# A change to a kernel

A Trainium2 kernel in raw Bass. Each change is traced through the code before it is run; then its result is given, and at the end why.

## The inputs

From the reference program:

~~~python
kernel_name = 'mk_gnn_ffn_d2_gnn_r8_52bdd5'
~~~

The reference program's inputs, by name, type and shape:

~~~text
x: float32 [6250, 256]
src: int32 [200000]
dst: int32 [200000]
edge_type_8: int32 [200000]
L0_gnn_weight: float32 [8, 256, 256]
L0_gnn_h_bias: float32 [256]
L0_gnn_loop_weight: float32 [256, 256]
L0_ffn_W_gat: float32 [256, 16]
L0_ffn_att_src: float32 [4, 4]
L0_ffn_att_dst: float32 [4, 4]
L0_ffn_b_gat: float32 [16]
L0_ffn_ln_gamma: float32 [16]
L0_ffn_ln_beta: float32 [16]
L0_ffn_W1: float32 [4, 256, 512]
L0_ffn_b1: float32 [4, 512]
L0_ffn_W2: float32 [4, 512, 256]
L0_ffn_b2: float32 [4, 256]
L0_ffn_edge_index: int32 [2, 131072]
L1_gnn_W_self: float32 [256, 256]
L1_gnn_W_neigh: float32 [256, 256]
L1_ffn_W_fx: float32 [256, 512]
L1_ffn_b_fx: float32 [512]
L1_ffn_W_x: float32 [256, 512]
L1_ffn_b_x: float32 [512]
L1_ffn_W_slice: float32 [64, 64]
L1_ffn_b_slice: float32 [64]
L1_ffn_W_q: float32 [64, 64]
L1_ffn_W_k: float32 [64, 64]
L1_ffn_W_v: float32 [64, 64]
L1_ffn_W_out: float32 [512, 256]
L1_ffn_b_out: float32 [256]
L1_ffn_temperature: float32 [1, 8, 1, 1]
~~~

## The kernel

This version passes the check below. Parts that the changes do not touch are left out, as marked.

~~~python
from contextlib import ExitStack
import concourse.bass as bass
from concourse import mybir
F32 = mybir.dt.float32
I32 = mybir.dt.int32
BF16 = mybir.dt.bfloat16
F16 = mybir.dt.float16
F32R = mybir.dt.float32r
ALU = mybir.AluOpType
ACT = mybir.ActivationFunctionType
AX_X = mybir.AxisListType.X
P = 128
D = 256
KH = D // P
N = 6250
NW = -(-N // P)
# ... lines 17 to 21 left out
GROUP = 8
BODY = 16
RING = 24
NT = -(-E // (P * BODY)) * BODY
NG = NT // GROUP
# ... lines 27 to 39 left out
GE = 131072
GT = GE // P
# ... lines 42 to 44 left out
GITEMS = -(-(GT + NW) // TURN) * TURN
GROUND = -(-GITEMS // P)
GSPACE = 8192
MAIN = -(-(GT * N * N // (GSPACE * GSPACE) + NW // 2 + 10) // TURN) * TURN
# ... lines 49 to 62 left out
DLOWS = (DENSE << LOGD) // (GROUP * P)
# ... lines 64 to 69 left out
ACCW = D + 1
# ... lines 71 to 82 left out
def wait_if(eng, sem, value):
    if not isinstance(value, int) or value > 0:
        eng.wait_ge(sem, value)
class Named:
    pass
class Phase(ExitStack):
# ... lines 89 to 91 left out
    def semaphore(self, name):
# ... lines 93 to 106 left out
        self.eng, self.sem, self.n = eng, sem, 0
# ... lines 108 to 112 left out
def front(nc, b, m):
    STATED = 7
    with Phase(nc) as ctx:
# ... lines 116 to 149 left out
        rows = sb("c_rows", [GROWS, 2, GROUP * P], I32)
        inside = sb("c_inside", [GROWS, 2, GROUP * P])
# ... lines 152 to 184 left out
        def _(eng):
# ... lines 186 to 188 left out
            g.did(eng.iota(b.ramp[:, :], pattern=[[1, 2 * P]], base=0, channel_multiplier=0,
# ... lines 190 to 204 left out
            g.did(eng.memset(b.accs[:, :, D:ACCW], 0.0))
# ... lines 206 to 231 left out
        def _(eng):
# ... lines 233 to 268 left out
            place = lambda x, rows: x[:, :].unsqueeze(2).broadcast_to([rows, 2, rows])
            one = lambda rows: b.ident[0:rows, 0:rows].unsqueeze(1).broadcast_to([rows, 2, rows])
# ... lines 271 to 292 left out
            by_group = lambda t: t.rearrange("p (g t) -> p g t", t=GROUP)
# ... lines 294 to 299 left out
            p.did(eng.tensor_reduce(widest[:, 0:1], across[0:1, 1, :, EARLY // GROUP // 2:GROWS], mybir.AxisListType.XY, ALU.max))
# ... lines 301 to 303 left out
            p.did(eng.tensor_tensor(by_early(ediff[:, :]), by_early(edsti[:, 0:EARLY]),
                                    ebasis[:, :].unsqueeze(2).broadcast_to([P, EGROUPS, EGROUP]), ALU.subtract))
            p.did(eng.tensor_tensor(by_group(b.edst[:, :]), by_group(edsti[:, :]),
                                    basis[:, :].unsqueeze(2).broadcast_to([P, NG, GROUP]), ALU.subtract))
# ... lines 308 to 370 left out
TALLIED = GT // GROUP
# ... lines 372 to 377 left out
def relation_table(nc, b, m):
# ... lines 379 to 384 left out
    RING = 8
# ... lines 386 to 391 left out
    with Phase(nc) as ctx:
# ... lines 393 to 405 left out
        ring = sb("r_ring", [P, RING, ACCW])
        onehot = [sb(f"r_onehot{s}", [P, P]) for s in range(RING)]
# ... lines 408 to 425 left out
        cleared = sem("r_cleared")
        gathered = [sem(f"r_gathered{s}") for s in range(RING)]
# ... lines 428 to 436 left out
        def _(eng):
# ... lines 438 to 452 left out
            eng.dma_start(b.sorted[0:GT, :].rearrange("(p q) e -> p (q e)", p=P), keys[flipped_from(TABLE_FLIPS)][:, :].bitcast(I32)).then_inc(kept, 16)
            eng.dma_start(b.sorted[GT:GT + 1, :], guard[:, :]).then_inc(kept, 16)
# ... lines 455 to 458 left out
        def _(eng):
            eng.iota(digits[:, 0, :], pattern=[[1, P]], base=0, channel_multiplier=0).then_inc(numbered, 1)
            eng.iota(odd[:, 0:1], pattern=[[0, 1]], base=0, channel_multiplier=1).then_inc(numbered, 1)
            eng.memset(ring[:, :, D:ACCW], 1.0).then_inc(numbered, 1)
            eng.wait_ge(numbered, 3)
            eng.wait_ge(b.written, 16 * RUNS)
            eng.sem_inc(cleared, 1)
            for t in range(EARLY):
                if t >= RING:
                    eng.wait_ge(summed, t - RING + 1)
                    eng.sem_inc(cleared, 1)
                eng.indirect_dma_start(ring[:, t % RING, 0:D], None, m["rows1"], bass.IndirectOffsetOnAxis(
                    ap=b.esrc[:, t:t + 1], axis=0)).then_inc(gathered[t % RING], 16)
        @block.vector
        def _(eng):
            v = Chain(eng, sorting)
            order = Sorted(v)
            def sort():
# ... lines 477 to 502 left out
                v.did(eng.tensor_copy(b.high[:, :], ends[:, 1, :]))
# ... lines 504 to 534 left out
                for k in range(LOGF + 1, LOGE + 1):
# ... lines 536 to 546 left out
                    for side in range(2):
                        eng.wait_ge(flipdone, 2 * across + side + 1)
                        v.did(eng.tensor_tensor(
                            into[:, side * BANK:(side + 1) * BANK].rearrange("f (b p) -> f b p", p=P),
                            flipped[side][:, :].rearrange("f (b p) -> f b p", p=P),
                            change[:, k - LOGF - 1, :].unsqueeze(1).broadcast_to([P, SIDE, P]), ALU.mult))
# ... lines 553 to 579 left out
            def add(g):
# ... lines 581 to 583 left out
                for side, mask in ((0, b.ewithin), (1, b.ebeyond)):
# ... lines 585 to 588 left out
                    eng.scalar_tensor_tensor(count, sums[g % 2][:, D:ACCW], mask[:, g:g + 1], count,
# ... lines 590 to 599 left out
            for t in range(EARLY):
                if t % 2 == 0:
                    wait_if(eng, summed, t - RING + 1)
                    eng.tensor_scalar(onehot[t % RING][:, :], b.ramp[:, 0:P], b.edst[:, t:t + 1], None,
                                      ALU.is_equal).then_inc(matched[0], 1)
# ... lines 605 to 613 left out
        def _(eng):
# ... lines 615 to 636 left out
            def gather_sum(t):
# ... lines 638 to 641 left out
                eng.wait_ge(gathered[t % RING], 16 * (t // RING + 1))
                eng.matmul(sums[g % 2][:, 0:ACCW], onehot[t % RING][:, :], ring[:, t % RING, :],
# ... lines 644 to 665 left out
        def _(eng):
# ... lines 667 to 681 left out
            def match(t):
                n = t // 2
                wait_if(eng, matched[1], n - 1)
                eng.activation(away[n % 2][:, :], b.ramp[:, 0:P], ACT.Abs, bias=b.edst[:, t:t + 1], scale=-1.0).then_inc(parted, 1)
                wait_if(eng, summed, t - RING + 1)
                eng.wait_ge(parted, n + 1)
                eng.activation(onehot[t % RING][:, :], away[n % 2][:, :], ACT.Relu, bias=b.ones[:, 0:1],
                               scale=-1.0).then_inc(matched[1], 1)
            copy(0)
            for w in range(NW):
                if w + 1 < NW:
                    copy(w + 1)
                for c in range(OUTS):
                    evacuate(w, c)
                    for t in tiles_at(step_of(w, c), RING - 1):
# ... lines 697 to 708 left out
def relation_sums(nc, b, m, table):
    ONEHOTS = 12
    RING = 19
    SIGNS = 12
    LEAD = 8
    HIGHS = 3
    CAT = ACCW + 7
# ... lines 716 to 718 left out
    GROUPS = TILES // GROUP
# ... lines 720 to 723 left out
    bias_at = [TILES // 2 + GROUP * j for j in range(RUNS)]
    adds = lambda g: 2 * g + min(g, TALLIED)
# ... lines 726 to 728 left out
    with Phase(nc) as ctx:
        sem = lambda name: ctx.semaphore(name)
        sb = lambda name, shape, dt=F32: ctx.enter_context(nc.sbuf_tensor(name, shape, dt))
        ring = sb("e1_ring", [P, RING, ACCW])
# ... lines 733 to 744 left out
        hot = [sb(f"k_hot{s}", [P, GROUP, NW], BF16) for s in range(HIGHS)]
# ... lines 746 to 753 left out
        high = sb("d_high", [P, DLOWS], I32)
# ... lines 755 to 764 left out
        highed = sem("k_highed")
        tallied = sem("k_tallied")
# ... lines 767 to 775 left out
        cleared = sem("e1_cleared")
        gathered = [sem(f"e1_gathered{s}") for s in range(RING)]
        matched = sem("e1_matched")
        summed = sem("e1_summed")
# ... lines 780 to 809 left out
        def _(eng):
# ... lines 811 to 813 left out
                               ACT.Copy).then_inc(halved, 1)
            def pairs():
                yield
                yield
                slot, side = 2, 0
                for k in range(1, LOGF):
                    for j in range(k - 1, -1, -1):
                        eng.wait_ge(stepped, slot)
                        pair(side, 1 << j)
                        slot, side = slot + 1, 1 - side
                        yield
                slot, side = slot + 1, 1 - side
                yield
                for j in range(LOGF - 1, -1, -1):
                    eng.wait_ge(stepped, slot)
                    pair(side, 1 << j)
                    slot, side = slot + 1, 1 - side
                    yield
                n = 0
                for k in range(LOGF + 1, LOGD + 1):
                    for _ in range(1 - slot % 2, 2):
                        slot += 1
                        yield
                    n += 1
                    slot, side = slot + 1, 1
                    yield
                    for j in range(k - 1, 6, -1):
                        eng.wait_ge(stepped, slot)
                        pair(side, 1 << (j - LOGF) if j >= LOGF else P << (j - 7))
                        slot, side = slot + 1, 1 - side
                        yield
                    for _ in range(1 - slot % 2, 2):
                        slot += 1
                        yield
                    n += 1
                    side = 0
                    for j in range(6, -1, -1):
                        eng.wait_ge(answered, n) if j == 6 else eng.wait_ge(stepped, slot)
                        pair(side, 1 << j)
                        slot, side = slot + 1, 1 - side
                        yield
            def sign_of(t):
                wait_if(eng, tallied, t - SIGNS + 1)
                eng.activation(sign[t % SIGNS][:, :], b.ramp[:, 0:P], ACT.Sign, bias=b.low[:, t:t + 1],
                               scale=1.0).then_inc(signed, 1)
            ready = 0
            for n, _ in enumerate(pairs()):
                while ready < min(GT, slot_at(n) + LEAD):
                    sign_of(ready)
                    ready += 1
            while ready < GT:
                sign_of(ready)
                ready += 1
        @block.gpsimd
        def _(eng):
            eng.memset(ring[:, :, D:ACCW], 1.0).then_inc(counted, 1)
            eng.iota(digits[:, 0, :], pattern=[[1, P]], base=0, channel_multiplier=0).then_inc(numbered, 1)
            eng.iota(odd[:, 0:1], pattern=[[0, 1]], base=0, channel_multiplier=1).then_inc(numbered, 1)
# ... lines 872 to 878 stand in the diff
        def _(eng):
            v = Chain(eng, ordered)
            def compare(side, out, reach, rising):
                runs = "p (a u b o c) -> p a u b o c"
                cut = lambda x: x[:, :].rearrange(runs, u=2, b=rising, o=2, c=reach)
                above = half[:, :].rearrange("p (a u b c) -> p a u b c", u=2, b=rising, c=reach)
                for u in range(2):
                    one, two = cut(keys[side])[:, :, u, :, 0, :], above[:, :, u, :, :]
                    v.did(eng.tensor_tensor(cut(out)[:, :, u, :, u, :], one, two, ALU.min))
                    v.did(eng.tensor_tensor(cut(out)[:, :, u, :, 1 - u, :], one, two, ALU.max))
            def rise(side, out, reach):
                cut = lambda x: x[:, :].rearrange("p (a o c) -> p a o c", o=2, c=reach)
                above = half[:, :].rearrange("p (a c) -> p a c", c=reach)
                v.did(eng.tensor_tensor(cut(out)[:, :, 0, :], cut(keys[side])[:, :, 0, :], above, ALU.min))
                v.did(eng.tensor_tensor(cut(out)[:, :, 1, :], cut(keys[side])[:, :, 0, :], above, ALU.max))
            def sort():
                eng.wait_ge(keyed, 32)
                eng.wait_ge(numbered, 2)
                v.did(eng.tensor_scalar(target[:, :], target[:, :], float(NOWHERE), None, ALU.min))
                v.did(eng.tensor_scalar(source[:, :], source[:, :], 13, KEYBIT, ALU.logical_shift_left, ALU.bitwise_or))
                v.did(eng.tensor_scalar(odd[:, 1:2], odd[:, 0:1], 1, None, ALU.bitwise_and))
                v.did(eng.tensor_scalar(digits[:, 1, :], digits[:, 0, :], DPARTS - 1, None, ALU.bitwise_and))
                v.settled()
                v.did(eng.tensor_scalar(oddsign[:, :], odd[:, 1:2], -2.0, 1.0, ALU.mult, ALU.add))
                v.did(eng.tensor_scalar(digits[:, 2, :], digits[:, 1, :], 1, None, ALU.logical_shift_right))
                eng.sem_inc(stepped, 1)
                yield
                v.settled()
                v.did(eng.tensor_tensor(keys[0][:, :].bitcast(I32), source[:, :], target[:, :], ALU.bitwise_or))
                v.did(eng.tensor_tensor(digits[:, 3, :], digits[:, 1, :], digits[:, 2, :], ALU.bitwise_xor))
                v.settled()
                for n in range(LOGD - LOGF):
                    v.did(eng.tensor_scalar(digits[:, n % 2, :], digits[:, 3, :], n, 1, ALU.logical_shift_right, ALU.bitwise_and))
                    v.settled()
                    v.did(eng.tensor_scalar(change[:, n, :], digits[:, n % 2, :], -2.0, 1.0, ALU.mult, ALU.add))
                v.settled()
                eng.sem_inc(stepped, 1)
                yield
                slot, side, pairs = 2, 0, 0
                for k in range(1, LOGF):
                    for j in range(k - 1, -1, -1):
                        pairs += 1
                        eng.wait_ge(halved, pairs)
                        compare(side, keys[1 - side], 1 << j, 1 << (k - 1 - j))
                        v.settled()
                        eng.sem_inc(stepped, 1)
                        slot, side = slot + 1, 1 - side
                        yield
                v.did(eng.tensor_scalar(keys[1 - side][:, :], keys[side][:, :], oddsign[:, 0:1], None, ALU.mult))
                v.settled()
                eng.sem_inc(stepped, 1)
                slot, side = slot + 1, 1 - side
                yield
                for j in range(LOGF - 1, -1, -1):
                    pairs += 1
# ... lines 934 to 940 left out
                for k in range(LOGF + 1, LOGD + 1):
# ... lines 942 to 949 left out
                    v.did(eng.tensor_tensor(
                        keys[1][:, :].rearrange("f (b p) -> f b p", p=P),
                        keys[0][:, :].rearrange("f (b p) -> f b p", p=P),
                        change[:, k - LOGF - 1, :].unsqueeze(1).broadcast_to([P, BLOCKS, P]), ALU.mult))
# ... lines 954 to 1014 left out
                v.did(eng.tensor_tensor(by_group(near[:, :]), by_group(held[:, :]),
                                        first[:, :].rearrange("p (u q) -> p u q", q=P).unsqueeze(2).broadcast_to(
# ... lines 1017 to 1022 left out
                v.did(eng.tensor_tensor(high[:, :], b.lows[:, :], b.spans[:, :], ALU.add))
                by_block = lambda x: x[:, :].rearrange("p (i g) -> p i g", i=DENSE)
                v.did(eng.tensor_reduce(lowest[:, :], by_block(b.lows), AX_X, ALU.min))
                v.settled()
                v.did(eng.tensor_reduce(highest[:, :], by_block(high), AX_X, ALU.max))
                v.did(eng.tensor_scalar(window[:, :], lowest[:, :], 7, None, ALU.arith_shift_right))
                yield
                v.settled()
                v.did(eng.tensor_tensor(over[:, :], highest[:, :], lowest[:, :], ALU.subtract))
                for i in range(DENSE):
                    v.did(eng.tensor_scalar(window[:, i:i + 1], window[:, i:i + 1], float(NW - DWINDOWS[i]), None, ALU.min))
                yield
                v.settled()
                v.did(eng.scalar_tensor_tensor(sides[:, 1, :], window[:, :], -float(P), lowest[:, :], ALU.mult, ALU.add))
                for i in range(DENSE):
                    v.did(eng.tensor_scalar(over[:, i:i + 1], over[:, i:i + 1], float(DWINDOWS[i] * P), None, ALU.is_ge))
                v.did(eng.tensor_scalar(worst[:, 0:1], worst[:, 0:1], float(P), None, ALU.is_ge))
                v.settled()
                v.did(eng.tensor_reduce(worst[:, 1:2], over[:, :], AX_X, ALU.max))
                v.did(eng.tensor_scalar(sides[:, 0, :], sides[:, 1, :], b.partition[:, 0:1], None, ALU.is_le))
                v.settled()
                v.did(eng.tensor_scalar(sides[:, 1, :], sides[:, 0, :], -1.0, 1.0, ALU.mult, ALU.add))
                v.did(eng.tensor_tensor(worst[:, 2:3], worst[:, 0:1], worst[:, 1:2], ALU.max))
                v.settled()
                v.did(eng.tensor_scalar(worst[:, 0:1], worst[:, 2:3], -float(NP + NOWHERE), None, ALU.mult))
                v.settled()
                v.did(eng.tensor_scalar(origin[:, :], window[:, :], float(P), worst[:, 0:1], ALU.mult, ALU.add))
                yield
                v.settled()
                spread = lambda x: x[:, :].rearrange("p (c i q) -> p c i q", c=BLOCKS, q=DPARTS)[:, :, 0:DENSE, :]
                v.did(eng.tensor_tensor(spread(held), spread(target),
                                        origin[:, :].unsqueeze(1).unsqueeze(3).broadcast_to([P, BLOCKS, DENSE, DPARTS]),
                                        ALU.subtract))
                v.settled()
                yield
                around = spread(target.bitcast(F32))
                for i in range(DENSE):
                    v.did(eng.tensor_scalar(around[:, :, i, :], spread(held)[:, :, i, :], float(DWINDOWS[i] * P),
                                            -float(DWINDOWS[i] * P), ALU.is_ge, ALU.mult))
                v.settled()
                v.did(eng.tensor_tensor(spread(held), spread(held), around, ALU.add))
                v.settled()
                eng.sem_inc(known, 1)
                yield
            joined = Chain(eng, merged)
            def add(g):
                n = EARLY // GROUP + g
                w = eng.value_load(b.wbase[0:1, n:n + 1], min_val=0, max_val=NW - 1)
                eng.wait_ge(summed, (g + 1) * GROUP)
                wait_if(eng, added, adds(g))
                if joined.n:
                    joined.settled()
                for side, mask in ((0, b.within), (1, b.beyond)):
                    window = b.accs[:, bass.ds(w + side, 1), :].rearrange("p a c -> p (a c)")
                    eng.scalar_tensor_tensor(window, sums[g % SUMS][:, 0:ACCW], mask[:, n:n + 1], window,
                                             ALU.mult, ALU.add).then_inc(added, 1)
                if g < TALLIED:
                    eng.tensor_tensor(b.times[:, :], b.times[:, :], sums[g % SUMS][:, CAT:CAT + NW], ALU.add).then_inc(added, 1)
            def mark(u):
                wait_if(eng, tallied, GROUP * (u - HIGHS + 1))
                eng.tensor_tensor(hot[u % HIGHS][:, :, :], b.ramp[:, 0:NW].unsqueeze(1).broadcast_to([P, GROUP, NW]),
                                  b.high[:, GROUP * u:GROUP * (u + 1)].unsqueeze(2).broadcast_to([P, GROUP, NW]),
                                  ALU.is_equal).then_inc(highed, 1)
            def lay(c, f):
                eng.wait_ge(flipped, c * FILLS + f + 1)
                wait_if(eng, multiplied, c)
                eng.tensor_copy(turned[:, :, 2 * f * P:2 * (f + 1) * P],
                                turning[:, :].rearrange("p (k n) -> p k n", k=KH)).then_inc(laid, 1)
            def join(c, g):
                eng.wait_ge(multiplied, c + 1)
                wait_if(eng, added, adds(g))
                if joined.n:
                    joined.settled()
                joined.did(eng.tensor_tensor(b.acc[:, c, :], b.acc[:, c, :], product[:, 0:ACCW], ALU.add))
            def lift(j):
                eng.wait_ge(restored, 16)
                eng.wait_ge(offset, 16)
                eng.tensor_tensor(b.x[:, RUN * j:RUN * (j + 1), :], b.x[:, RUN * j:RUN * (j + 1), :],
                                  bias[:, :].unsqueeze(1).broadcast_to([P, RUN, D]), ALU.add).then_inc(biased, 1)
            sorting = sort()
            summing = 0
            eng.memset(b.times[:, :], 0.0).then_inc(emptied, 1)
            eng.wait_ge(emptied, 1)
            mark(0)
            for t in range(TILES):
                wait_if(eng, summed, t - ONEHOTS + 1)
                eng.tensor_scalar(onehot[t % ONEHOTS][:, :], b.ramp[:, 0:P], b.edst[:, EARLY + t:EARLY + t + 1], None,
                                  ALU.is_equal).then_inc(matched, 1)
                if t % GROUP == 2 and t // GROUP + 1 < TALLIED:
                    mark(t // GROUP + 1)
                if t % GROUP == 4 and t // GROUP >= 1:
                    add(summing)
                    summing += 1
                if t - 1 in put_at:
                    c, f = put_at[t - 1]
                    if f < FILLS:
                        lay(c, f)
                    if f == 0 and c > 0:
                        join(c - 1, summing)
                if t - 1 == PUT(CHUNKS * PUTS):
                    join(CHUNKS - 1, summing)
                if t in bias_at:
                    lift(bias_at.index(t))
                if t >= SORTB and t % SORTB in SLOTS:
                    next(sorting, None)
            assert next(sorting, None) is None
            add(GROUPS - 1)
            eng.wait_ge(added, adds(GROUPS))
            joined.settled()
            eng.wait_ge(biased, RUNS)
        @block.tensor
        def _(eng):
            eng.wait_ge(counted, 1)
            def turn(n):
                eng.wait_ge(asked, n + 1)
                for q in range(BLOCKS):
                    mm = eng.transpose(keys[0][:, q * P:(q + 1) * P], held[:, q * P:(q + 1) * P], b.ident[:, :])
                mm.then_inc(answered, 1)
            def spread(n):
                eng.wait_ge(asked, n + 1)
                for side in range(2):
                    mm = eng.matmul(keys[1][:, side * BANK:(side + 1) * BANK].rearrange("p (u q) -> p u q", q=P),
                                    pick[:, side, :],
                                    held[:, :].rearrange("p (u two q) -> p u two q", two=2, q=P)[:, :, side, :],
                                    start=True, stop=True)
                mm.then_inc(answered, 1)
            def put(c, f):
                if f < FILLS:
                    wait_if(eng, laid, c * FILLS + f)
                    for k in range(KH):
                        for two in range(2):
                            mm = eng.transpose(turning[:, (2 * k + two) * P:(2 * k + two + 1) * P],
                                               b.x[:, c * RELS + 2 * f + two, k * P:(k + 1) * P], b.ident[:, :])
                    mm.then_inc(flipped, 1)
                    return
                if f == FILLS:
                    eng.wait_ge(laid, (c + 1) * FILLS)
                    wait_if(eng, merged, c)
                    for q in range(RELS):
                        at = P - ENODES - ENODES * q
                        eng.matmul(product[:, D:ACCW], b.nodes[:, at:at + P], b.counted[:, c * RELS + q:c * RELS + q + 1],
                                   start=(q == 0), stop=(q == RELS - 1))
                for r in (2 * (f - FILLS), 2 * (f - FILLS) + 1):
                    for k in range(KH):
                        mm = eng.matmul(product[:, 0:D], turned[:, k, :].rearrange("p (n r) -> p r n", r=RELS)[:, r, :],
                                        b.weights[:, k, r, :], start=(r == 0 and k == 0), stop=(r == RELS - 1 and k == KH - 1))
                if f == PUTS - 1:
                    mm.then_inc(multiplied, 1)
            def tally(t):
                eng.wait_ge(signed, t + 1)
                eng.wait_ge(highed, t // GROUP + 1)
                eng.matmul(sums[t // GROUP % SUMS][:, CAT:CAT + NW], sign[t % SIGNS][:, :],
                           hot[t // GROUP % HIGHS][:, t % GROUP, :], start=False, stop=(t % GROUP == GROUP - 1),
                           skip_group_check=True).then_inc(tallied, 1)
            for t in range(TILES):
                for n, slot in enumerate(ASKED):
                    if t == SORTB * (2 + slot // 2):
                        (turn if n < len(ASKED) - 1 else spread)(n)
                if t in put_at:
                    put(*put_at[t])
                g = t // GROUP
                if t % GROUP == 0:
                    wait_if(eng, added, adds(g - SUMS + 1))
                if t % GROUP and t < GT:
                    tally(t)
                eng.wait_ge(matched, t + 1)
                eng.wait_ge(gathered[t % RING], 16 * (t // RING + 1))
                eng.matmul(sums[g % SUMS][:, 0:ACCW], onehot[t % ONEHOTS][:, :], ring[:, t % RING, :],
                           start=(t % GROUP == 0), stop=(t % GROUP == GROUP - 1)).then_inc(summed, 1)
                if t % GROUP == 0 and t < GT:
                    tally(t)
def neighbour_sums(nc, b, table, halves):
    ONEHOTS = BODY
    RING = 12
    MARKS = 8
    TIMES = 3
    AHEAD = 8
    FROM = DENSE * DTILES
    TILES = NT - FROM
    GROUPS = DENSE * DGROUPS
    COUPLES = ((0, DENSE - 1), (1, DENSE - 2), (2, DENSE - 3), (3, DENSE - 4))
    assert DENSE == 2 * len(COUPLES)
    COUPLE = 2 * DGROUPS
    block = lambda k: COUPLES[k // COUPLE][k % 2]
    edges_of = lambda k: block(k) * DGROUPS + k % COUPLE // 2
    wide = lambda k: DWINDOWS[block(k)]
    WIDTHS = [sum(DWINDOWS[n] for n in couple) for couple in COUPLES]
    TOTALS = 4
    FULL = [-(-width // 2) for width in WIDTHS]
    banks = [[(sum(FULL[0:c]) + i) % TOTALS for i in range(FULL[c])] for c in range(len(COUPLES))]
    TAKEN_BY = [sum(WIDTHS[0:c]) + 2 * c for c in range(len(COUPLES) + 1)]
    chunks = lambda k: [(0, wide(k) * P)] if wide(k) * P <= BANK else [(0, wide(k) * P // 2), (wide(k) * P // 2, wide(k) * P // 2)]
    units = [sum(len(chunks(i)) for i in range(0, k)) for k in range(GROUPS + 1)]
    COST = [3 + 4 * wide(k) for k in range(GROUPS)]
    tile_of = [sum(COST[0:k]) * (TILES - BODY) // sum(COST) for k in range(GROUPS)]
    groups_at = [[] for _ in range(TILES)]
    for k, at in enumerate(tile_of):
        groups_at[at].append(k)
    def part(n, q):
        c = next(c for c, couple in enumerate(COUPLES) if n in couple)
        q += DWINDOWS[COUPLES[c][0]] if n == COUPLES[c][1] else 0
        return total[banks[c][q // 2]][:, q % 2, :]
    def column(tile):
        return tile % BLOCKS * P + tile // BLOCKS
    with Phase(nc) as ctx:
        sem = lambda name: ctx.semaphore(name)
        sb = lambda name, shape, dt=F32: ctx.enter_context(nc.sbuf_tensor(name, shape, dt))
        ring = sb("e2_ring", [P, RING, 2, D], F32R)
        onehot = [sb(f"e2_onehot{s}", [P, P], F32R) for s in range(ONEHOTS)]
        rampw = sb("e2_rampw", [P, DWIDE * P], F16)
# ... lines 1233 to 1242 left out
        cleared = sem("e2_cleared")
        gathered = [sem(f"e2_gathered{s}") for s in range(RING)]
# ... lines 1245 to 1249 left out
        tallied = sem("e2_tallied")
# ... lines 1251 to 1266 left out
        def _(eng):
            def copy(g):
                wait_if(eng, spread, g - TIMES + 1)
                for u, (at, n) in enumerate(chunks(g), units[g]):
                    eng.wait_ge(tallied, u + 1)
# ... lines 1272 to 1275 left out
        def _(eng):
# ... lines 1277 to 1281 left out
            for t in range(TILES):
                if t >= RING:
                    eng.wait_ge(summed, t - RING + 1)
                    eng.sem_inc(cleared, 1)
                eng.indirect_dma_start(ring[:, t % RING, :, :].rearrange("p n d -> p (n d)").bitcast(F32), None, halves, bass.IndirectOffsetOnAxis(
                    ap=b.esrc[:, FROM + t:FROM + t + 1], axis=0)).then_inc(gathered[t % RING], 16)
        @block_ctx.vector
        def _(eng):
            a, k = Chain(eng, added), Chain(eng, taken)
            def add(g):
                w = eng.value_load(b.wbase[0:1, FROM // GROUP + g:FROM // GROUP + g + 1], min_val=0, max_val=NW - 1)
                eng.wait_ge(summed, (g + 1) * GROUP)
# ... lines 1294 to 1297 left out
                for side, mask in ((0, b.within), (1, b.beyond)):
                    window = b.accs[:, bass.ds(w + side, 1), 0:D].rearrange("p a c -> p (a c)")
                    a.did(eng.scalar_tensor_tensor(window, sums[g % 2][:, 0:D], mask[:, FROM // GROUP + g:FROM // GROUP + g + 1],
                                                   window, ALU.mult, ALU.add))
            def mark(g):
                if g >= MARKS // 2:
                    eng.wait_ge(tallied, units[g - MARKS // 2 + 1])
                for two in range(2):
                    tile = 2 * edges_of(g) + two
                    eng.tensor_scalar(row[g % (MARKS // 2)][:, two, :], rampr[:, :],
                                      b.dsrc[:, column(tile):column(tile) + 1], None, ALU.is_equal).then_inc(marked, 1)
                    eng.tensor_scalar(place[(2 * g + two) % MARKS][:, 0:wide(g) * P], rampw[:, 0:wide(g) * P],
                                      b.ddst[:, column(tile):column(tile) + 1], None, ALU.is_equal).then_inc(marked, 1)
# ... lines 1311 to 1324 left out
            for t in range(TILES):
                wait_if(eng, summed, t - ONEHOTS + 1)
                eng.tensor_scalar(onehot[t % ONEHOTS][:, :], b.ramp[:, 0:P], b.edst[:, FROM + t:FROM + t + 1], None,
                                  ALU.is_equal).then_inc(matched, 1)
                for g in groups_at[t]:
                    mark(g)
# ... lines 1331 to 1333 left out
                if t % GROUP == 4 and t // GROUP >= 1:
                    add(t // GROUP - 1)
            add(TILES // GROUP - 1)
# ... lines 1337 to 1341 left out
        def _(eng):
            def outer(g):
                eng.wait_ge(marked, 4 * (g + 1))
                for u, (at, n) in enumerate(chunks(g), units[g]):
# ... lines 1346 to 1350 left out
                    mm.then_inc(tallied, 1)
# ... lines 1352 to 1366 left out
            for t in range(TILES):
                s, g8 = t % RING, t // GROUP
                if t % GROUP == 0:
                    wait_if(eng, added, 2 * (g8 - 1))
                eng.wait_ge(matched, t + 1)
                eng.wait_ge(gathered[s], 16 * (t // RING + 1))
                for half in range(2):
                    mm = eng.matmul(sums[g8 % 2][:, 0:D], onehot[t % ONEHOTS][:, :], ring[:, s, half, :],
                                    start=(half == 0 and t % GROUP == 0), stop=(half == 1 and t % GROUP == GROUP - 1))
# ... lines 1376 to 1383 left out
def far_edges(nc, b, table, rows, use, reach, targets):
    with Phase(nc) as ctx:
        sem = lambda name: ctx.semaphore(name)
        sb = lambda name, shape, dt=F32: ctx.enter_context(nc.sbuf_tensor(name, shape, dt))
        got = sb(f"{use}_got", [P, ACCW])
# ... lines 1389 to 1403 left out
        cleared = sem(f"{use}_cleared")
# ... lines 1405 to 1407 left out
        def _(eng):
            far = eng.value_load(reach[0:1, 0:1], min_val=-NP, max_val=NP)
            eng.memset(got[:, D:ACCW], 1.0).then_inc(counted, 1)
            with eng.If(far > P - 1):
                eng.dma_start(edsti[:, :], targets).then_inc(brought, 16)
                with eng.Fori(0, NT) as t:
                    eng.wait_ge(indexed, t + 1)
                    eng.sem_inc(cleared, 1)
                    eng.indirect_dma_start(got[:, 0:D], None, table, bass.IndirectOffsetOnAxis(
                        ap=index[:, 0:1], axis=0)).then_inc(gathered, 16)
                eng.sem_inc(cleared, 1)
        @block.vector
        def _(eng):
            far = eng.value_load(reach[0:1, 0:1], min_val=-NP, max_val=NP)
            with eng.If(far > P - 1):
                eng.wait_ge(brought, 16)
                eng.sem_inc(added, 1)
                with eng.Fori(0, NT) as t:
# ... lines 1426 to 1433 left out
                    with eng.Fori(0, NW) as w:
# ... lines 1435 to 1438 left out
                        eng.tensor_scalar(onehot[:, :], b.ramp[:, 0:P], shifted[:, 0:1], None,
                                          ALU.is_equal).then_inc(matched, 1)
                        eng.wait_ge(summed, t * NW + w + 2)
                        eng.tensor_tensor(b.acc[:, w, :], b.acc[:, w, :], sums[:, 0:ACCW],
# ... lines 1443 to 1446 left out
        def _(eng):
            far = eng.value_load(reach[0:1, 0:1], min_val=-NP, max_val=NP)
            eng.wait_ge(counted, 1)
            eng.sem_inc(cleared, 1)
            with eng.If(far > P - 1):
                eng.sem_inc(summed, 1)
                with eng.Fori(0, NT) as t:
                    eng.wait_ge(gathered, 16 * (t + 1))
                    eng.sem_inc(cleared, 1)
                    with eng.Fori(0, NW) as w:
                        eng.wait_ge(matched, (t * NW + w) * 2 + 2)
                        eng.matmul(sums[:, 0:ACCW], onehot[:, :], got[:, :], start=True,
                                   stop=True).then_inc(summed, 1)
                eng.sem_inc(cleared, 1)
def attention_inputs(nc, b, m, a):
# ... lines 1462 to 1467 left out
    CHUNK = 4
# ... lines 1469 to 1471 left out
    with Phase(nc) as ctx:
# ... lines 1473 to 1538 left out
        tallied = sem("i_tallied")
# ... lines 1540 to 1594 left out
        def _(eng):
# ... lines 1596 to 1605 left out
            def tally(j):
                eng.wait_ge(joined, j + 1)
                for w in range(RUN * j, RUN * (j + 1)):
                    eng.bn_stats(stats[:, w, :], b.x[:, w, :]).then_inc(tallied, 1)
            def spreads(j):
                eng.wait_ge(tallied, RUN * (j + 1))
# ... lines 1612 to 1643 left out
            step(eng.tensor_tensor(below[:, :, :], b.lasts[:, :].unsqueeze(1).broadcast_to([P, NW, FLAT // P]),
                                   bound[:, :].bitcast(F32).unsqueeze(2).broadcast_to([P, NW, FLAT // P]), ALU.is_lt))
# ... lines 1646 to 1677 left out
            step(eng.tensor_tensor(passed[:, :, :], item[:, :].unsqueeze(2).broadcast_to([P, GROUND, NW]),
                                   start[:, :].unsqueeze(1).broadcast_to([P, GROUND, NW]), ALU.is_ge))
            v.did(eng.tensor_reduce(window[:, :], passed[:, :, :], AX_X, ALU.add))
            step(eng.tensor_tensor(weighed[:, :, :], passed[:, :, :], excess[:, :].unsqueeze(1).broadcast_to([P, GROUND, NW]), ALU.mult))
            step(eng.tensor_reduce(first[:, :], weighed[:, :, :], AX_X, ALU.add))
            step(eng.scalar_tensor_tensor(first[:, :], item[:, :], float(P), first[:, :], ALU.mult, ALU.add))
            eng.tensor_scalar(tile[:, :], first[:, :], float(GT * P), None, ALU.min).then_inc(tiled, 1)
# ... lines 1685 to 1700 left out
            step(eng.scalar_tensor_tensor(word[:, :, :].bitcast(F32), window[:, :].unsqueeze(2).broadcast_to([P, GROUND, P]), float(-P),
# ... lines 1702 to 1705 left out
            for q in range(CHUNKS):
                low, high = q * CHUNK * P, min(GROUND, (q + 1) * CHUNK) * P
                eng.wait_ge(lifted, q + 1)
                eng.tensor_copy(a.esrc[:, low:high], crossed[0][:, 0:high - low]).then_inc(laiddown, 1)
                eng.tensor_copy(a.edst[:, low:high], crossed[1][:, 0:high - low]).then_inc(laiddown, 1)
            eng.wait_ge(laiddown, 2 * CHUNKS)
            step(eng.scalar_tensor_tensor(a.near[:, :], spread[:, :], float(-P), a.edst[:, :], ALU.mult, ALU.add))
            def collect(half):
                low, high = halves[half]
                eng.wait_ge(multiplied, high)
                eng.tensor_copy(a.rows[:, low:high, 0:HE], product[half][:, 0:(high - low) * HE].rearrange(
# ... lines 1717 to 1722 left out
            for side, out in ((0, a.rows[:, :, HE:SRCW]), (1, a.drows[:, :, 0:HEADS])):
                g.did(eng.tensor_tensor(weighted[:, :, :], a.rows[:, :, 0:HE],
                                        att[:, side, :].unsqueeze(1).broadcast_to([P, NW, HE]), ALU.mult))
# ... lines 1726 to 1746 left out
            g.did(eng.tensor_copy(a.peak[:, :, :], upper[:, :].unsqueeze(1).broadcast_to([P, NW, HEADS])))
# ... lines 1748 to 1828 left out
def far_peaks(nc, b, a):
    with Phase(nc) as ctx:
# ... lines 1831 to 1854 left out
        only = sb("q_only", [P, NW, HEADS])
# ... lines 1856 to 1860 left out
        cleared = sem("q_cleared")
# ... lines 1862 to 1883 left out
        def _(eng):
            wide = eng.value_load(a.wide[0:1, 0:1], min_val=0, max_val=1)
            eng.memset(values[:, :, HE:SRCW], 0.0).then_inc(numbered, 1)
            with eng.If(wide > 0):
# ... lines 1888 to 1890 left out
                with eng.Fori(0, GITEMS) as t:
                    eng.wait_ge(indexed, t + 1)
                    eng.sem_inc(cleared, 1)
# ... lines 1894 to 1896 left out
                eng.sem_inc(cleared, 1)
                eng.dma_start(a.target_rows.rearrange("(w p) c -> p w c", p=P), trows[:, :, :]).then_inc(kept, 16)
                eng.wait_ge(kept, 16)
                with eng.Fori(0, REST) as t:
                    eng.wait_ge(chosen, 2 * t + 2)
                    eng.sem_inc(cleared, 1)
# ... lines 1903 to 1906 left out
                eng.sem_inc(cleared, 1)
            eng.memset(top[0:1, 0:1], 0.0).then_inc(cleared, 1)
        @block.vector
        def _(eng):
            wide = eng.value_load(a.wide[0:1, 0:1], min_val=0, max_val=1)
            eng.wait_ge(numbered, 1)
            with eng.If(wide > 0):
# ... lines 1914 to 1916 left out
                with eng.Fori(0, GITEMS) as t:
# ... lines 1918 to 1929 left out
                    with eng.Fori(0, NW) as w:
                        n = (t * NW + w) * STEPS
                        eng.tensor_scalar(match[:, :], across[:, HEADS, :], node[:, bass.ds(w, 1)], None,
                                          ALU.is_equal).then_inc(stepped, 1)
# ... lines 1934 to 1940 left out
                        eng.tensor_tensor(masked[:, :, :], masked[:, :, :],
                                          floor[:, :].unsqueeze(1).broadcast_to([P, HEADS, P]),
# ... lines 1943 to 1957 left out
                p.did(eng.tensor_tensor(only[:, :, :], only[:, :, :], nowhere[:, :].unsqueeze(2).broadcast_to([P, NW, HEADS]), ALU.add))
# ... lines 1959 to 1991 left out
                f.did(eng.tensor_tensor(by_head(values[:, :, 0:HE]), by_head(values[:, :, 0:HE]),
                                        logit.unsqueeze(3).broadcast_to([P, REST, HEADS, EXPERTS]), ALU.mult))
# ... lines 1994 to 1997 left out
                with eng.Fori(0, REST) as t:
# ... lines 1999 to 2002 left out
                    with eng.Fori(0, NW) as w:
# ... lines 2004 to 2006 left out
                        eng.tensor_scalar(match[:, :], b.ramp[:, 0:P], shifted[:, 0:1], None,
                                          ALU.is_equal).then_inc(placed, 1)
# ... lines 2009 to 2019 left out
        def _(eng):
            wide = eng.value_load(a.wide[0:1, 0:1], min_val=0, max_val=1)
            with eng.If(wide > 0):
# ... lines 2023 to 2033 left out
                eng.sem_inc(cleared, 1)
# ... lines 2035 to 2068 left out
def attention_edges(nc, b, m, a):
# ... lines 2070 to 2075 left out
    with Phase(nc) as ctx:
# ... lines 2077 to 2084 left out
        ramp = sb("t_ramp", [P, P], BF16)
# ... lines 2086 to 2116 left out
        cleared = sem("t_cleared")
# ... lines 2118 to 2169 left out
        def _(eng):
            def body(t, s, units):
                eng.wait_ge(indexed, t + 1)
                eng.sem_inc(cleared, 1)
                if first_turn(t, 1):
                    eng.wait_ge(a.sourced, 16)
                    eng.sem_inc(cleared, 1)
                if not first_turn(t, 2):
                    eng.wait_ge(valued, t - 1)
                    eng.sem_inc(cleared, 1)
# ... lines 2180 to 2210 left out
        def _(eng):
            def copy(t, s):
                eng.tensor_copy(index[s][:, :], a.esrc[:, bass.ds(TURN * t, TURN)]).then_inc(indexed, 1)
            def match(t, s):
                wait_if(eng, looked, t - 1)
                eng.wait_ge(spread[s], 8 * (t - s) + 16)
                eng.tensor_scalar(pick[s][:, :, :], near[s][:, :, :], a.partition[:, 0:1], None,
                                  ALU.is_equal).then_inc(matched, 1)
            def put(t, s):
                wait_if(eng, summed, t - 1)
                for q in range(TURN):
                    eng.tensor_scalar(place[s][:, q, :], ramp[:, :], a.near[:, bass.ds(TURN * t + q, 1)], None,
                                      ALU.is_equal).then_inc(placed, 1)
# ... lines 2224 to 2248 left out
            def split(t, s):
                eng.wait_ge(weighed, 2 * t + 2)
                factor = whole[:, :, HE:SRCW].unsqueeze(3).broadcast_to([P, TURN, HEADS, EXPERTS])
# ... lines 2252 to 2258 left out
            def bias(u):
# ... lines 2260 to 2263 left out
                eng.tensor_tensor(stage[s][:, :, :], out[s][:, :, :], b2[:, e, :].unsqueeze(1).broadcast_to([P, 2, D]),
# ... lines 2265 to 2277 left out
            def repeat():
                f = Chain(eng, repeated)
                f.did(eng.tensor_tensor(given[:, :, :], a.drows[:, :, 0:HEADS],
                                        a.last[:, HE:SRCW].unsqueeze(1).broadcast_to([P, NW, HEADS]), ALU.add))
# ... lines 2282 to 2288 left out
                f.did(eng.tensor_tensor(given[:, :, :], power[:, :, :], a.count[:, :].unsqueeze(2).broadcast_to([P, NW, HEADS]), ALU.mult))
                f.settled()
                f.did(eng.tensor_tensor(several[:, :, :, :], given[:, :, :].unsqueeze(3).broadcast_to([P, NW, HEADS, EXPERTS]),
                                        a.last[:, 0:HE].rearrange("p (h e) -> p h e", e=EXPERTS).unsqueeze(1).broadcast_to(
# ... lines 2293 to 2299 left out
            eng.tensor_copy(ramp[:, :], b.ramp[:, 0:P]).then_inc(emptied, 1)
# ... lines 2301 to 2382 left out
def gates(nc, b, m, a):
    with Phase(nc) as ctx:
# ... lines 2385 to 2417 left out
        def _(eng):
# ... lines 2419 to 2422 left out
            wide = lambda t: t.unsqueeze(2).broadcast_to([P, NW, HE])
            param = lambda n: params[:, n, :].unsqueeze(1).broadcast_to([P, NW, HE])
# ... lines 2425 to 2432 left out
            step(eng.tensor_tensor(mixed[:, :, :].rearrange("p w (h e) -> p w h e", e=EXPERTS),
                                   a.rows[:, :, 0:HE].rearrange("p w (h e) -> p w h e", e=EXPERTS),
                                   own[:, 2, :, :].unsqueeze(3).broadcast_to([P, NW, HEADS, EXPERTS]), ALU.mult))
# ... lines 2436 to 2439 left out
            step(eng.tensor_tensor(mixed[:, :, :].rearrange("p w (h e) -> p w h e", e=EXPERTS),
                                   mixed[:, :, :].rearrange("p w (h e) -> p w h e", e=EXPERTS),
                                   own[:, 1, :, :].unsqueeze(3).broadcast_to([P, NW, HEADS, EXPERTS]), ALU.mult))
# ... lines 2443 to 2469 left out
            eng.tensor_tensor(score[:, :, :], score[:, :, :],
                              stat[:, 0, :].unsqueeze(2).broadcast_to([P, NW, EXPERTS]),
# ... lines 2472 to 2476 left out
            step(eng.tensor_tensor(a.gate[:, :, :], score[:, :, :],
                                   stat[:, 1, :].unsqueeze(2).broadcast_to([P, NW, EXPERTS]), ALU.mult))
def blend(nc, b, a):
# ... lines 2480 to 2482 left out
    with Phase(nc) as ctx:
# ... lines 2484 to 2491 left out
        cleared = ctx.semaphore("m_cleared")
# ... lines 2493 to 2503 left out
        def _(eng):
            eng.memset(b.accs[:, :, :], 0.0).then_inc(cleared, 1)
            eng.wait_ge(cleared, 1)
# ... lines 2507 to 2543 left out
def sparse_table(nc, b, m):
# ... lines 2545 to 2555 left out
    with Phase(nc) as ctx:
# ... lines 2557 to 2591 left out
        cleared = sem("n_cleared")
# ... lines 2593 to 2623 left out
        def _(eng):
# ... lines 2625 to 2632 left out
            eng.memset(less[:, :], -1.0).then_inc(cleared, 1)
# ... lines 2634 to 2724 left out
        def _(eng):
# ... lines 2726 to 2741 left out
            eng.wait_ge(cleared, 1)
# ... lines 2743 to 2796 left out
def neighbours_and_weights(nc, b, m, f):
    with Phase(nc) as ctx:
# ... lines 2799 to 2818 left out
        tallied = sem("l_tallied")
# ... lines 2820 to 2844 left out
        def _(eng):
# ... lines 2846 to 2849 left out
            def count(j):
                eng.wait_ge(added, j + 1)
                for w in range(RUN * j, RUN * (j + 1)):
                    eng.bn_stats(stats[:, w, :], b.x[:, w, :]).then_inc(tallied, 1)
# ... lines 2854 to 2860 left out
            eng.wait_ge(tallied, NW)
# ... lines 2862 to 2869 left out
            for k in range(KH):
                v.did(eng.tensor_tensor(f.wlogit[:, k, :].rearrange("p (h g) -> p h g", h=SH),
                                        joined[k][:, :].rearrange("p (h g) -> p h g", h=SH),
                                        cool[:, :].unsqueeze(2).broadcast_to([P, SH, SG]), ALU.mult))
            v.did(eng.tensor_tensor(f.blogit[:, :].rearrange("p (h g) -> p h g", h=SH),
                                    bias[:, :].rearrange("p (h g) -> p h g", h=SH),
                                    cool[:, :].unsqueeze(2).broadcast_to([P, SH, SG]), ALU.mult))
# ... lines 2877 to 2890 left out
def slice_tokens(nc, b, f):
    XNS = 4
    with Phase(nc) as ctx:
# ... lines 2894 to 2896 left out
        xn = [sb(f"k_xn{s}", [P, ACCW]) for s in range(XNS)]
# ... lines 2898 to 2922 left out
        spread = lambda t: t.unsqueeze(2).broadcast_to([P, SH, SG])
        @block.gpsimd
        def _(eng):
            for s in range(XNS):
                eng.memset(xn[s][:, D:ACCW], 1.0).then_inc(ones, 1)
# ... lines 2928 to 2982 left out
        def _(eng):
# ... lines 2984 to 2996 left out
            def tokens(w, s, nodes):
# ... lines 2998 to 3002 left out
                for q in range(SB):
                    mm = eng.matmul(f.tokens[q][:, 0:ACCW], soft[s][0:nodes, q * P:(q + 1) * P], xn[w % XNS][0:nodes, :],
# ... lines 3005 to 3015 left out
def slice_attention(nc, b, f):
    with Phase(nc) as ctx:
# ... lines 3018 to 3021 left out
        mean = sb("j_mean", [P, SB, ACCW])
# ... lines 3023 to 3039 left out
        spread = lambda t: t.unsqueeze(2).broadcast_to([SG, SH, SG])
        head = lambda t, h: t[0:SD, h * SG:(h + 1) * SG]
        @block.gpsimd
        def _(eng):
            eng.tensor_tensor(b.x[:, :, :], b.x[:, :, :], f.bout[:, :].unsqueeze(1).broadcast_to([P, NW, D]),
# ... lines 3045 to 3047 left out
        def _(eng):
# ... lines 3049 to 3052 left out
            for q in range(SB):
                v.did(eng.tensor_scalar(share[:, q:q + 1], f.tokens[q][:, D:ACCW], 1e-5, None, ALU.add))
            v.settled()
            step(eng.reciprocal(share[:, :], share[:, :]))
            for q in range(SB):
                v.did(eng.tensor_scalar(mean[:, q, :], f.tokens[q][:, 0:ACCW], share[:, q:q + 1], None, ALU.mult))
# ... lines 3059 to 3095 left out
        def _(eng):
            eng.wait_ge(ve, f.steps[0])
            for q in range(SB):
                for k in range(KH):
                    eng.transpose(bank[k][:, q * P:(q + 1) * P], mean[:, q, k * P:(k + 1) * P], b.ident[:, :])
                mm = eng.transpose(bank[2][0:1, q * P:(q + 1) * P], mean[:, q, D:ACCW], b.ident[:, :])
# ... lines 3102 to 3187 left out
def build(nc, m):
# ... lines 3189 to 3202 left out
    with ExitStack() as ctx:
# ... lines 3204 to 3208 left out
        b.ramp = sb("ramp", [P, 2 * P])
        b.wstart = sb("wstart", [P, NW])
        b.lasts = sb("lasts", [P, FLAT // P])
        b.sorted = nc.dram_tensor("sorted_edges", [GT + 1, P], I32).ap()
# ... lines 3213 to 3215 left out
        with ExitStack() as inner:
            ib = lambda name, shape, dt=F32: inner.enter_context(nc.sbuf_tensor(name, shape, dt))
            b.big = big = ib("big", [P, (NW + 1) * ACCW])
            b.accs = big[:, :].rearrange("p (w c) -> p w c", c=ACCW)
# ... lines 3220 to 3230 left out
            with Phase(nc) as first:
# ... lines 3232 to 3247 left out
                b.low = fb("low", [P, GT])
                b.high = fb("high", [P, GT], BF16)
# ... lines 3250 to 3269 left out
def laid_out(i, np):
# ... lines 3271 to 3275 left out
    return {
# ... lines 3277 to 3280 left out
        "dst_rows": dst.reshape(GROWS, NG // GROWS, GROUP * P),
# ... lines 3282 to 3306 left out
~~~

## The check

Each version is built for the chip and then run in the instruction-level simulator with its race detector on. The run must end, and the outputs must be finite and agree with the reference within bounds. A version can fail by a data race, a semaphore race, a deadlock, NaN or inf, wrong values, a read of memory that it has not written, or a refusal by the build. The simulator fills memory that was never written with NaN and refuses most reads of bytes that still belong to an earlier tile.

## Change 1, to the kernel above

~~~diff
--- before.py
+++ after.py
@@ -872,7 +872,7 @@
             for t in range(TILES):
                 if t >= RING:
                     eng.wait_ge(summed, t - RING + 1)
-                    eng.sem_inc(cleared, 1)
+                    eng.memset(ring[:, t % RING, D:ACCW], 1.0).then_inc(cleared, 1)
                 eng.indirect_dma_start(ring[:, t % RING, 0:D], None, table, bass.IndirectOffsetOnAxis(
                     ap=b.erow[:, EARLY + t:EARLY + t + 1], axis=0)).then_inc(gathered[t % RING], 16)
         @block.vector
~~~

### Trace

1. The diff has one hunk, in the gpsimd block of `relation_sums`. For each `t >= RING` it replaces `eng.sem_inc(cleared, 1)` with `eng.memset(ring[:, t % RING, D:ACCW], 1.0).then_inc(cleared, 1)`. It touches `e1_ring` (`[P, RING, ACCW]`, RING = 19, ACCW = 257), column 256 of slot `t % 19`, and semaphore `e1_cleared`. The number of increments is unchanged.

2. Is the operand legal? `ring` is an SBUF F32 tensor. `ring[:, t % RING, D:ACCW]` is `[128, 1]`: one 4-byte element in each partition, at element offset slot*257+256, inside the row of 19*257 elements. The Trainium skill's GPSIMD page lists `memset` among that engine's operations, and PSUM is not touched. No space is added. This closes.

3. Does the count on `cleared` still fit? Before, it rose by 1 per trip for t = 19 up to TILES-1. It still does, now on completion of an engine instruction. No printed line of `relation_sums` waits on `cleared`. No deadlock and no semaphore race arises from the printed lines.

4. Does the memset overwrite a value still being read? Trips by hand:
   - t = 19: `eng.wait_ge(summed, t - RING + 1)` waits for 1. The matmul of tile 0, which read slot 0, increments `summed` on completion.
   - t = 40: slot 2, waits for 22. Tile 21 was the last reader of slot 2 and is the 22nd increment.
   - t = TILES-1: waits for TILES-19, which covers tile TILES-20, the previous reader of that slot.

   The write after read closes by `summed`.

5. Is it ordered with the first full-width memset? `eng.memset(ring[:, :, D:ACCW], 1.0).then_inc(counted, 1)` writes column 256 of every slot. The tensor block begins with `eng.wait_ge(counted, 1)`, before any matmul. A `summed` value of 1 therefore implies that this memset has landed, and the new one follows it. This closes.

6. Does it collide with the gather? `eng.indirect_dma_start(ring[:, t % RING, 0:D], ...)` writes columns 0 to 255 of the slot, while the memset writes column 256. These bytes are disjoint. The gather of the same trip starts without awaiting the memset, but no byte is written by both.

7. Who reads column 256 after the memset? The tensor block has `eng.matmul(sums[g % SUMS][:, 0:ACCW], onehot[t % ONEHOTS][:, :], ring[:, t % RING, :], ...)`. Its moving operand is all 257 columns. Just before it stand `eng.wait_ge(matched, t + 1)` and `eng.wait_ge(gathered[t % RING], 16 * (t // RING + 1))`.
   - t = 19: it waits for `matched` >= 20, set by vector, and `gathered[0]` >= 32, set by the second DMA into slot 0.
   - t = 40: `matched` >= 41 and `gathered[2]` >= 48.
   - The matmul has no wait on `cleared`. `counted` >= 1 covers only the initial memset.

8. Do the other waits carry the order indirectly? `matched` comes from vector's `tensor_scalar`, whose `wait_if(eng, summed, t - ONEHOTS + 1)` follows matmuls and not the new memset. `added`, `signed`, `highed` and `tallied` come from vector, scalar and tensor work that never waits for `cleared` in the printed lines. The only candidate is `gathered`, through Pool queue order: memset first, DMA second.

9. Does queue order on Pool imply that the memset has completed? The Trainium skill's GPSIMD page states that completion gates whatever waits on the instruction's semaphore and does not hold back the next Pool instruction. Each core goes on when its own share is done. SWDGE descriptors are made by a pair of Q7 cores, and nothing on that page shows that the other cores have written their 16 partitions of the memset when the gather starts. `gathered` attests the DMA's data, and not a memset that Pool has not awaited. The memset's own signal is `cleared`, and no wait on it precedes the DMA.

10. Does the time of the DMA make this safe? The gather costs about 2 µs and the memset writes one element per partition, so it will almost always land first. That is timing and not an order, and a race detector goes by ordering edges. `relation_table` shows the contrast: its ring memset increments `numbered`, and `eng.wait_ge(numbered, 3)` stands before its DMAs, so its `gathered` does carry the order.

11. Could values go wrong? Column 256 is already 1.0 from the first memset and is rewritten with 1.0. Either order gives the matmul 1.0, so there is no NaN and no changed count. Only the unordered access remains.

12. Weighing: legality, slot reuse against the matmul's reads, counts and values all close. The fault found is that the memset of column 256 in slot `t % RING` and the matmul read of tile t have no completion edge between them, first at t = 19 in slot 0. The forecast is a data race on `e1_ring`. The doubt is whether the detector credits in-order Pool issue before a DMA as completion.

Verdict before the run: it fails with a data race (chance of passing: 24 in 100).

### Result

The version failed with a data race.

~~~text
RaceCondition: Single-core race (core 0)
READ(e1_ring) without proper synchronization with prior op WRITE(e1_ring) which is Pool instruction #578, but this READ is only synchronized with Pool instructions through #558.
Prior Instruction I-16429 :  PL Memset wait:S[e1_summed]>=1 out=[dt.float32@e1_ring_set+256:[[4883, 128], [1, 1]]] mode=Const constant=1065353216  update:S[e1_cleared]++1
Current Instruction I-28646 :  PE Matmult wait:S[e1_gathered0]>=32 out=[dt.float32@e1_sums0_set:[[512, 128], [1, 257]]] in=[dt.float32@e1_ring_set:[[4883, 128], [1, 257]], dt.float32@e1_onehot7_set:[[128, 128], [1, 128]]] start_tensor_calc=False stop_tensor_calc=False tile_size=(128, 128) tile_position=(0, 0)  update:S[e1_summed]++1
~~~

## Trying a fix

Step 9 found this fault. Pool #578 is the t = 19 memset of slot 0, column 256; the PE read waits for `gathered0` >= 32 and is ordered with Pool only through #558. Pool must await the memset's own `cleared` count before issuing that trip's gather.

~~~diff
--- before.py
+++ after.py
@@ -874,4 +874,5 @@
                     eng.wait_ge(summed, t - RING + 1)
                     eng.memset(ring[:, t % RING, D:ACCW], 1.0).then_inc(cleared, 1)
+                    eng.wait_ge(cleared, t - RING + 1)
                 eng.indirect_dma_start(ring[:, t % RING, 0:D], None, table, bass.IndirectOffsetOnAxis(
                     ap=b.erow[:, EARLY + t:EARLY + t + 1], axis=0)).then_inc(gathered[t % RING], 16)
~~~

The memset of trip t is increment t - RING + 1 of `cleared`: 1 at t = 19, 22 at t = 40. The gather is then issued only after it completes, so the matmul's wait on `gathered` covers both writes. The next increment follows the wait, so no semaphore race or deadlock arises, and no space is added. The doubts are whether the DMA's completion passes on what Pool had awaited, and a left-out use of `cleared`; both look small. Chance of passing: 91 in 100.

The patched version passed the check.

The run confirms that a Pool wait on `cleared` before the gather closes the race, and that `gathered` then carries the memset's completion to the matmul; the patched version was not run on a chip. The memset stays, and the patch gives up its overlap with issuing the same trip's gather. "Pool must await" is too strong: a wait on `cleared` in the tensor block, before the matmul, would order the pair too; that version was not run.

## Why change 1 failed

The deciding rule comes from the Trainium skill's GPSIMD page: completion of a Pool instruction gates what waits on its semaphore and does not hold back the next Pool instruction, here the gather. Before the change `eng.sem_inc(cleared, 1)` wrote nothing to the ring. Column 256 was written once, under `counted`, for which the tensor block waits before its first matmul.

The memset puts 1.0 over a 1.0 that has already landed, and the gather leaves that column alone. By the printed code the sums stay right, so only the checker objects (not run on a chip).

The trace in hindsight. The forecast was right. Steps 7 to 9 decided it, and they hold. The counts hold on recount: at t = 40, slot 2, `summed` 22, `gathered[2]` 48; at the last trip `summed` TILES-19. Step 10's "almost always land first" is a timing guess that no run shows, and the finding does not rest on it. The first result settles the doubt of step 12: the detector does not credit Pool issue order before a DMA as completion of the memset. The patched version shows the other half: with the wait on `cleared` in between, the DMA's semaphore does carry it. Step 11's claim that the values stay 1.0 in either order follows from the printed writes; the first run stopped at the race, and the patched version ran only the ordered case.

To carry over. When a Pool write is added just before a Pool-issued DMA into the same buffer, check that the reader, or the DMA's issue, is ordered after the write's completion, by a wait (on the write's own semaphore, say, directly or through another engine's wait) or by an explicit drain of Pool before the DMA; without such an order the DMA's semaphore does not vouch for that write.
